# A change to a kernel

A Trainium2 kernel in raw Bass. Each change is traced through the code before it is run; then its result is given, and at the end why.

## The inputs

From the reference program:

~~~python
kernel_name = 'mk_adj_resnorm_d2_adj_r2_a782b7'
_drawn_inputs = setup_inputs
def setup_inputs(seed: int=0):
    np.random.seed(seed)
    _w = jnp.asarray
    def _rec_inputs():
        import jax
        import jax.numpy as jnp
        _gk = jax.random.key(seed)
        x = -0.0002928 + 1 * jax.random.normal(jax.random.fold_in(_gk, 1), (2048, 512), jnp.float32)
        _a = jax.random.bernoulli(jax.random.fold_in(_gk, 2), 0.00390625, (2048, 2048))
        _af = _a.astype(jnp.float32)
        adj = _af
        return (x, adj)
    x, adj = _rec_inputs()
    def _L0_gnn_setup():
        import jax, jax.numpy as jnp
        import numpy as np
        N = 2048
        D_IN = 512
        H = 16
        DH = D_IN // H
        ALPHA = 0.2
        MASK_VAL = -65500.0
        key = jax.random.key(seed)
        ks = jax.random.split(key, 7)
        x = jax.random.normal(ks[0], (N, D_IN), dtype=jnp.float32)
        adj = jax.random.randint(ks[1], (N, N), 0, 2).astype(jnp.float32)
        s = 1.0 / np.sqrt(D_IN)
        W_seq = jax.random.normal(ks[2], (D_IN, D_IN), dtype=jnp.float32) * s
        a1 = jax.random.normal(ks[3], (DH,), dtype=jnp.float32) / np.sqrt(DH)
        a2 = jax.random.normal(ks[4], (DH,), dtype=jnp.float32) / np.sqrt(DH)
        W_out = jax.random.normal(ks[5], (D_IN, D_IN), dtype=jnp.float32) * s
        b_out = jax.random.normal(ks[6], (D_IN,), dtype=jnp.float32) * 0.01
        return {'x': x, 'adj': adj, 'W_seq': W_seq, 'a1': a1, 'a2': a2, 'W_out': W_out, 'b_out': b_out}
    _L0_gnn_all = _L0_gnn_setup()
    _L0_gnn_in = {k: v for k, v in _L0_gnn_all.items() if k in ('W_seq', 'a1', 'a2', 'W_out', 'b_out')}
    del _L0_gnn_all
    def _L1_gnn_setup():
        import jax, jax.numpy as jnp
        import numpy as np
        N = 4096
        D = 512
        def adjacent_mat(adj):
            adj = adj + jnp.eye(adj.shape[0], dtype=adj.dtype)
            deg = jnp.sum(adj, axis=1)
            dinv = jnp.where(deg > 0, deg ** (-0.5), 0.0).astype(adj.dtype)
            return dinv[:, None] * adj * dinv[None, :]
        key = jax.random.key(seed)
        k1, k2 = jax.random.split(key)
        x = jax.random.normal(k1, (N, D), dtype=jnp.float32)
        Coefficient2 = 1e-08 * jnp.ones((N, N), dtype=jnp.float32)
        A = jax.random.uniform(k2, (N, N), dtype=jnp.float32)
        return {'x': x, 'Coefficient2': Coefficient2, 'A': A}
    _L1_gnn_all = _L1_gnn_setup()
    _L1_gnn_in = {k: v for k, v in _L1_gnn_all.items() if k in ()}
    del _L1_gnn_all
    return {'x': x, 'adj': adj, 'L0_gnn_W_seq': _L0_gnn_in['W_seq'], 'L0_gnn_a1': _L0_gnn_in['a1'], 'L0_gnn_a2': _L0_gnn_in['a2'], 'L0_gnn_W_out': _L0_gnn_in['W_out'], 'L0_gnn_b_out': _L0_gnn_in['b_out']}
def setup_inputs(seed=0):
    import zlib
    import numpy as np
    out = dict(_drawn_inputs(seed))
    spreads = {}
    factors = {}
    for name, (base, spread) in spreads.items():
        noise = np.random.default_rng([zlib.crc32(name.encode()), seed]).standard_normal(out[name].shape)
        drawn = base * np.exp(spread * noise) if base else spread * noise
        out[name] = jnp.asarray(drawn.astype(out[name].dtype))
    for name, factor in factors.items():
        out[name] = (out[name] * factor).astype(out[name].dtype)
    return out
~~~

## The kernel

This version passes the check below. Parts that the changes do not touch are left out, as marked.

~~~python
import concourse.bass as bass
from concourse import mybir
from contextlib import ExitStack
N, D, H = 2048, 512, 16
P = 128
NB = N // P
KB = D // P
# ... lines 8 to 36 stand in the diff
OWN_AT = [0, 2]
CUT_AT = [4, 5, 6, 7, 9]
AHEAD = 3
QCUTS = [0, 4, 8, 12, 14, NB]
Q = len(QCUTS) - 1
EARLY = KB - 1
# ... lines 43 to 47 left out
XCUTS = [0, 1, 2, 4, 8, 12, NB]
# ... lines 49 to 68 left out
def build(nc, x, x_turned, adj, w_seq, a1, a2, w_out, b_out, out):
    ctx = ExitStack()
    with ctx:
        def sb(name, shape, dt):
            return ctx.enter_context(nc.sbuf_tensor(name, shape, dt))
        def sem(name):
            return ctx.enter_context(nc.semaphore(name))
        K = 1024
        NST = 4
        adjT = sb("adjT", [P, NB, N], u8)
        S8 = sb("S8", [P, NB, N], u8)
        big = sb("big", [P, 64 * K], u8)
# ... lines 81 to 104 stand in the diff
        degp = sb("degp", [P, NB, 4], fp32)
        deg = sb("deg", [P, NB], fp32)
        dinv = sb("dinv", [P, NB], fp32)
        stats = sb("stats", [P, 2, 6], fp32)
        mv = sb("mv", [P, 4, 2], fp32)
        rstd = sb("rstd", [P, 4], fp32)
        G8 = big[:, 0:32 * K].rearrange("p (b n) -> p b n", b=NB)
        stage = big[:, 32 * K:64 * K].bitcast(fp32).rearrange("p (s n) -> p s n", s=NST)
        spare = vals[:, 1, :, :].rearrange("p b c -> p (b c)")
# ... lines 114 to 116 left out
        xT = seq[:, :, :, :].rearrange("p b h c -> p b (h c)")[:, :, 0:D].rearrange("p b (k i) -> p b k i", k=KB)
        W = rows[:, 1, :].rearrange("p (k n) -> p k n", k=KB)
# ... lines 119 to 121 left out
        masks = big[:, :].rearrange("p (s b n) -> p s b n", s=2, b=NB)
        z16 = big[:, 0:32 * K].bitcast(fp16).rearrange("p (b s n) -> p b s n", b=NB, s=2)
        r16 = big[:, 32 * K:64 * K].bitcast(fp16).rearrange("p (b s n) -> p b s n", b=NB, s=2)
        WO = big[:, 32 * K:40 * K].bitcast(fp32).rearrange("p (k n) -> p k n", k=KB)
# ... lines 126 to 130 left out
        vf = vals[:, :, :, :].rearrange("p s b c -> p (s b c)")[:, 0:6 * K].bitcast(fp32)
# ... lines 132 to 134 left out
        hid = seq[:, :, :, :].rearrange("p b h c -> p b (h c)")[:, :, 0:D]
        x1 = hid
        s_steps, s_rest = s_schedule()
# ... lines 138 to 144 stand in the diff
        bias_in = sem("bias_in")
        x_in = [sem(f"x_in{k}") for k in range(len(XCUTS) - 1)]
        adj_in = [sem(f"adj_in{k}") for k in range(NST)]
        consts = sem("consts")
# ... lines 149 to 164 left out
        s_ok = sem("s_ok")
# ... lines 166 to 168 left out
        prep = sem("prep")
# ... lines 170 to 174 left out
        e_in = sem("e_in")
        e_ok = sem("e_ok")
        scal_ok = sem("scal_ok")
        rows_in = [sem(f"rows_in{k}") for k in range(2)]
        act_masked = sem("act_masked")
# ... lines 180 to 192 stand in the diff
        deg_r = sem("deg_r")
        deg_ok = sem("deg_ok")
        wo_in = sem("wo_in")
# ... lines 196 to 220 left out
        block = ctx.enter_context(nc.Block())
# ... lines 222 to 224 left out
        def times_a(engine, s, done):
            engine.tensor_tensor(wtmp[:, s, :, :].rearrange("p k (h d) -> p (k h) d", d=DH),
                                 W.rearrange("p k (h d) -> p (k h) d", d=DH),
                                 a12[:, s, :].unsqueeze(1).broadcast_to((P, KB * H, DH)),
                                 ALU.mult).then_inc(done, 1)
# ... lines 230 to 232 left out
        def _(sp):
            def load_x(q):
                b0, b1 = XCUTS[q], XCUTS[q + 1]
                sp.dma_start(xT[:, b0:b1, :, :].rearrange("p b k i -> p b (k i)"), x_turned[:, b0:b1, :])\
# ... lines 237 to 240 left out
            sp.dma_start(a12[:, 0, :], a1.rearrange("(o d) -> o d", o=1).broadcast_to((P, DH))).then_inc(a12_in, 16)
            sp.dma_start(a12[:, 1, :], a2.rearrange("(o d) -> o d", o=1).broadcast_to((P, DH))).then_inc(a12_in, 16)
            for q in range(1, len(XCUTS) - 1):
                load_x(q)
            for b in range(NB):
# ... lines 246 to 249 left out
                if b == ROWS_OUT:
# ... lines 251 to 254 left out
                    sp.dma_start(rows[:, 0, :], a_dram[0:1, :].broadcast_to((P, N))).then_inc(rows_in[0], 16)
            sp.wait_ge(seq_mm, NB)
            sp.dma_start(rows[:, 1, :], a_dram[1:2, :].broadcast_to((P, N))).then_inc(rows_in[1], 16)
            with sp.Fori(0, (H - 2) // 2) as hp:
                for k in range(2):
                    h = hp * 2 + k
                    sp.wait_ge(masked, hp * (2 * NB) + NB * (k + 1))
                    sp.dma_start(rows[:, k, :], a_dram[bass.ds(h + 2, 1), :].broadcast_to((P, N)))\
                      .then_inc(rows_in[k], 16)
            sp.wait_ge(group_done, NG * H)
            sp.dma_start(WO, w_out.rearrange("(k p) n -> p k n", p=P)).then_inc(wo_in, 16)
            sp.dma_start(bias, b_out.rearrange("(o d) -> o d", o=1).broadcast_to((P, D))).then_inc(bias_in, 16)
            sp.wait_ge(group_done, NG * (H + 1))
# ... lines 268 to 273 left out
                sp.dma_start(out_v[b], o_sb[:, b % 2, :]).then_inc(out_done[b % 2], 16)
            for k in range(2):
                sp.wait_ge(out_done[k], 16 * NB // 2)
# ... lines 277 to 285 stand in the diff
            pool.affine_select(out=ident[:, :], in_=ident[:, :], compare_op=ALU.not_equal, fill=1.0,
                               base=0, pattern=[[-1, P]], channel_multiplier=1).then_inc(consts, 1)
            for k in range(KB):
# ... lines 289 to 291 left out
            def fill(b):
                pool.wait_ge(emp, b + 1)
                pool.wait_ge(adj_in[b % NST], 16 * (b // NST + 1))
                if b >= 2:
                    pool.wait_ge(adj_turned, 4 * (b - 1))
                pool.tensor_scalar(adjm[:, b % 2, :], stage[:, b % NST, :], empty[:, b:b + 1], ONE8,
# ... lines 298 to 361 stand in the diff
                    .then_inc(less1, 1)
            less_one(0)
            less_one(1)
            for n in range(2 * NB):
# ... lines 366 to 369 left out
                pool.tensor_scalar(rstd[:, s:s + 1], mv[:, s, 1:2], 1.0, EPS, ALU.mult, ALU.add).then_inc(var_ok, 1)
                pool.wait_ge(var_ok, n + 1)
                pool.tensor_tensor(rstd[:, s:s + 1], rstd[:, s:s + 1], chalf[:, 0:1], ALU.pow).then_inc(rstd_ok, 1)
        @block.scalar
        def _(act):
            def halve(b):
                act.wait_ge(adj_in[b % NST], 16 * (b // NST + 1))
                act.activation(G8[:, b, :].bitcast(fp8), stage[:, b % NST, :], ACT.Copy, scale=0.5,
                               accum_out=rsum[:, b:b + 1], saturate=False).then_inc(g_ok, 1)
            def adjt_out(b, c):
                act.wait_ge(adj_turned, 4 * b + c + 1)
                act.activation(adjT[:, 4 * c:4 * c + 4, b * P:(b + 1) * P].bitcast(fp8),
                               pb[2 + c][:, :].rearrange("p (j n) -> p j n", j=4),
                               ACT.Copy, saturate=False).then_inc(adjT_act, 1)
            def seq_out(b):
                act.wait_ge(seq_mm, b + 1)
                act.activation(seq[:, b, :, 0:DH], pb[b % 2][:, :].rearrange("p (h d) -> p h d", h=H),
                               ACT.Copy).then_inc(seq_ok, 1)
            for c in range(4):
                act.wait_ge(abrow_mm, c + 1)
                act.activation(abrow[:, c * CH:(c + 1) * CH], pb[4 + c][0:2 * H, :], ACT.Copy).then_inc(abrow_ok, 1)
                if c < AHEAD:
                    halve(c)
            for b in range(FIRST):
                seq_out(b)
# ... lines 395 to 413 stand in the diff
                            adjt_out(r, c)
                        if kind == "adj" and c == 2 and r + AHEAD < NB:
                            halve(r + AHEAD)
                seq_out(b)
                if b >= len(TURNED) - 1:
                    if compared == 0:
                        act.wait_ge(adjm_ok, NB)
                        act.wait_ge(adj_turned, 4 * NB)
                        act.wait_ge(rows_in[0], 16)
                    for _ in range((COMPS0 + [0] * NB)[b - len(TURNED) + 1]):
                        compare(1, compared, 0)
                        compared += 1
# ... lines 426 to 445 stand in the diff
                    act.wait_ge(o_mm, b - 1)
                act.activation(hT[:, b % 2, k0:k1, :],
                               pb[b % 2][:, k0 * P:k1 * P].rearrange("p (k n) -> p k n", k=k1 - k0),
                               ACT.Copy).then_inc(hT_ok, 1)
            def expo(b):
# ... lines 451 to 453 left out
                act.activation(t2[:, b % 2, :], t1[:, b % 4, :], ACT.Exp).then_inc(ex_ok, 1)
            def z_high(b):
                act.wait_ge(x1_ok, b + 1)
                act.activation(z16[:, b, 0, :], x1[:, b, :], ACT.Copy, scale=dinv[:, b:b + 1]).then_inc(z_hi_ok, 1)
            def lowpart(n, dst):
                act.wait_ge(lo32_ok, n + 1)
                act.activation(dst, t3[:, n % 2, :], ACT.Copy, scale=LOW).then_inc(part_ok, 1)
            for b in range(2):
                turn(b, b + 1, 0, EARLY)
            for b in range(2):
                turn(b, b + 3, EARLY, KB)
# ... lines 465 to 473 left out
            def lowsum(n):
# ... lines 475 to 477 left out
                act.activation(t2[:, n % 2, :], pb[bank_of(n) + 1][:, :], ACT.Copy, scale=1.0 / LOW)\
# ... lines 479 to 485 left out
        def _(dve):
# ... lines 487 to 490 left out
            for s, product in ((1, wmul), (0, wmul1)):
                dve.wait_ge(product, 1)
# ... lines 493 to 501 stand in the diff
                dve.scalar_tensor_tensor(G8[:, b, b * P:(b + 1) * P].bitcast(fp8), ident[:, :], 0.5,
                                         G8[:, b, b * P:(b + 1) * P].bitcast(fp8),
                                         ALU.mult, ALU.add, saturate=False).then_inc(g_done, 1)
            for b in range(AHEAD - 1):
                halved(b)
            def maximum():
                ab_v = pb[7][:, :].rearrange("p (b s h) -> p b s h", s=2, h=H)
                dve.wait_ge(ab_mm, 1)
                dve.tensor_copy(up[:, :, :], ab_v[:, :, 0, :]).then_inc(ab_ok, 1)
# ... lines 511 to 514 left out
                dve.tensor_scalar(negb[:, :, :], bcol[:, :, :], -1.0, None, ALU.mult).then_inc(prep, 1)
            def top_of():
                dve.wait_ge(top_turned, 1)
                dve.tensor_reduce(top[:, 0:1], pb[6][0:H, 0:P], axis=AX.X, op=ALU.max).then_inc(top_ok, 1)
                dve.wait_ge(top_ok, 1)
                dve.tensor_scalar(top[:, 1:1 + H], ident[0:H, 0:H], top[:, 0:1], None, ALU.mult).then_inc(top_ok, 1)
            def less_max():
                dve.wait_ge(top_mm, 1)
                dve.tensor_copy(bmax[:, :], pb[6][:, P:P + H]).then_inc(bmax_ok, 1)
                dve.wait_ge(bmax_ok, 1)
# ... lines 525 to 533 stand in the diff
                                pb[2 + c][:, :].rearrange("p (j n) -> p j n", j=4),
                                saturate=False).then_inc(adjT_dve, 1)
            def s_out(n, r, c, bank):
                dve.wait_ge(s_turned, n + 1)
                dve.scalar_tensor_tensor(S8[:, r, c * CH:(c + 1) * CH].bitcast(fp8), bank[:, :], 1.0,
                                         G8[:, r, c * CH:(c + 1) * CH].bitcast(fp8), ALU.mult, ALU.add,
                                         accum_out=degp[:, r, c:c + 1], saturate=False).then_inc(s_ok, 1)
            def own_compare(slot, t, h):
                dve.tensor_scalar(masks[:, slot, t, :], rows[:, 1 - slot, :], negb[:, t, bass.ds(h, 1)],
                                  ONE8, ALU.is_gt, ALU.mult).then_inc(dve_cmp, 1)
            def cut(slot, t):
                m = masks[:, slot, t, :].bitcast(u32)
                dve.tensor_tensor(m, m, adjT[:, t, :].bitcast(u32), ALU.bitwise_and).then_inc(masked, 1)
            n = own = cuts = 0
            for b in range(FIRST, NB):
                if b == MAX_AT:
                    maximum()
                if b == LESS_AT:
# ... lines 552 to 558 stand in the diff
                for k, small in enumerate(beside(b, todo)):
                    for kind, r, c in small:
                        if kind == "s":
                            s_out(n, r, c, pb[s_bank(n)])
                            n += 1
                        elif c % 2:
# ... lines 565 to 570 left out
                    if quarter == 0:
                        dve.wait_ge(rows_in[0], 16)
# ... lines 573 to 575 left out
                    if quarter in OWN_AT:
                        own_compare(1, NACT0 + own, 0)
                        own += 1
                    if quarter in CUT_AT:
                        dve.wait_ge(act_masked, cuts + 1)
# ... lines 581 to 593 stand in the diff
                    own_compare(slot, nact + s, h)
                dve.wait_ge(act_masked, acts + (s + 1))
                cut(slot, s)
# ... lines 597 to 609 stand in the diff
                dve.wait_ge(act_masked, t + 1)
                cut(1, t)
# ... lines 612 to 651 stand in the diff
            def stat(n, src):
                dve.wait_ge(mv_ok, n)
# ... lines 654 to 658 left out
            def elu(b):
# ... lines 660 to 662 left out
                dve.scalar_tensor_tensor(e, e, 1.0, xres[:, b % 2, :], ALU.min, ALU.add).then_inc(elu_ok, 1)
                dve.wait_ge(elu_ok, b + 1)
                dve.scalar_tensor_tensor(t, t, 0.0, e, ALU.max, ALU.add).then_inc(res_ok, 1)
                dve.wait_ge(res_ok, b + 1)
                stat(b, t)
            def left_over(n, src, scal, high):
                if n >= 2:
                    dve.wait_ge(part_ok, n - 1)
                dve.scalar_tensor_tensor(t3[:, n % 2, :], src, scal, high, ALU.mult, ALU.subtract)\
                   .then_inc(lo32_ok, 1)
            def norm(b):
                dve.wait_ge(rstd_ok, b + 1)
                dve.tensor_scalar(x1[:, b, :], t1[:, b % 4, :], mv[:, b % 4, 0:1], rstd[:, b % 4:b % 4 + 1],
                                  ALU.subtract, ALU.mult).then_inc(x1_ok, 1)
# ... lines 677 to 681 left out
            dve.wait_ge(prep, 4)
# ... lines 683 to 697 left out
            for b in range(NB):
                total(b)
                dve.tensor_scalar(r16[:, b, 0, :], t1[:, b % 4, :], dinv[:, b:b + 1], None, ALU.mult).then_inc(hi_ok, 1)
                dve.wait_ge(hi_ok, b + 1)
                left_over(NB + b, t1[:, b % 4, :], dinv[:, b:b + 1], r16[:, b, 0, :])
            def scale_out(b):
# ... lines 704 to 707 left out
                dve.tensor_scalar(o_sb[:, b % 2, :], t1[:, n % 4, :], mv[:, n % 4, 0:1],
                                  rstd[:, n % 4:n % 4 + 1], ALU.subtract, ALU.mult).then_inc(o_ok, 1)
            for b in range(NB):
                n = NB + b
                t, part = t1[:, n % 4, :], t2[:, n % 2, :]
# ... lines 713 to 725 left out
        def _(pe):
            i8m = ident8[:, :]
            pe.sem_inc(group_done, NG)
            def project(b, k):
# ... lines 730 to 735 left out
                last = pe.matmul(pb[b % 2][:, :], xT[:, b, k, :], W[:, k, :], start=(k == 0), stop=(k == KB - 1))
                if k == KB - 1:
                    last.then_inc(seq_mm, 1)
            def turn_adj(b, c):
# ... lines 740 to 743 left out
                for j in range(4):
                    jb = 4 * c + j
                    last = pe.matmul(pb[2 + c][:, j * P:(j + 1) * P],
                                     adjm[:, b % 2, jb * P:(jb + 1) * P].bitcast(fp8), i8m,
                                     start=(j == 0), stop=(j == 3), skip_group_check=True)
                last.then_inc(adj_turned, 1)
            def turn_s(n, r, c):
                bank, k = pb[s_bank(n)], n - s_first
# ... lines 752 to 754 left out
                if k in (4, 5):
                    pe.wait_ge(s_ok, s_first)
                elif k >= 6:
                    pe.wait_ge(s_ok, n - 5)
                elif k < 0 and n >= 2:
                    pe.wait_ge(s_ok, n - 1)
                for j in range(4):
                    last = pe.matmul(bank[:, j * P:(j + 1) * P],
                                     G8[:, 4 * c + j, r * P:(r + 1) * P].bitcast(fp8), i8m,
                                     start=(j == 0), stop=(j == 3), skip_group_check=True)
                last.then_inc(s_turned, 1)
# ... lines 766 to 769 left out
            for c in range(4):
                for b in range(4 * c, 4 * c + 4):
                    if b >= FIRST and b in XCUTS:
                        pe.wait_ge(x_in[XCUTS.index(b)], 16)
                for k in range(KB):
# ... lines 775 to 781 stand in the diff
                    pe.wait_ge(abrow_ok, 2)
                if b == TURN_AT:
                    pe.wait_ge(abrow_ok, 4)
                    for j in range(NB):
                        last = pe.matmul(pb[7][:, j * 2 * H:(j + 1) * 2 * H], abrow[:, j * P:(j + 1) * P],
                                         ident[0:2 * H, 0:2 * H], start=True, stop=True)
                    last.then_inc(ab_mm, 1)
# ... lines 789 to 795 left out
                for k in range(KB):
                    project(b, k)
                    if b == TOP_AT and k == 0:
                        pe.wait_ge(bmax_p, 1)
                        pe.transpose(pb[6][0:H, 0:P], bmaxp[:, :], ident[:, :]).then_inc(top_turned, 1)
                    if b == TOP_AT and k == KB - 1:
                        pe.wait_ge(top_ok, 2)
                        pe.matmul(pb[6][:, P:P + H], ones16[:, :], top[:, 1:1 + H], start=True, stop=True)\
                          .then_inc(top_mm, 1)
                    for kind, r, c in quarters[k]:
                        if kind == "adj":
# ... lines 807 to 815 left out
            pe.wait_ge(adjT_dve, 2 * NB)
            pe.wait_ge(seq_ok, NB)
# ... lines 818 to 850 stand in the diff
                last.then_inc(h_turned, 1)
            def project_out(b, k0, k1):
                for k in range(k0, k1):
                    last = pe.matmul(pb[2 + b % 2][:, :], hT[:, b % 2, k, :], WO[:, k, :],
# ... lines 855 to 870 stand in the diff
                if 2 <= b + 1 < NB:
                    pe.wait_ge(hT_ok, b + 2)
# ... lines 873 to 876 left out
                project_out(b, EARLY if b < 2 else 0, KB)
            def term(n, s, jb, left, right):
                b = n % NB
                last = pe.matmul(pb[bank_of(n) + s][:, :], left[:, jb, b * P:(b + 1) * P].bitcast(fp8),
                                 right[:, jb, s, :], start=(jb == 0), stop=(jb == NB - 1))
                if jb == NB - 1:
                    last.then_inc(p2_mm if s == 0 else p2_mm_low, 1)
            def two_products(n, left, right, ready):
                if n >= 3:
                    pe.wait_ge(p2_sum, n - 2)
                for jb in range(NB):
                    pe.wait_ge(part_ok, ready + jb + 1)
                    for m in (n, n + 1):
                        term(m, 1, jb, left, right)
                        term(m, 0, jb, left, right)
            def product(n, left, right):
                if n >= 4:
                    pe.wait_ge(p2_sum, n - 3)
# ... lines 895 to 901 stand in the diff
                product(n, S8, z16)
            two_products(NB, adjT, r16, NB)
            for n in range(NB + 2, 2 * NB):
                product(n, adjT, r16)
_INS = ["x", "adj", "L0_gnn_W_seq", "L0_gnn_a1", "L0_gnn_a2", "L0_gnn_W_out", "L0_gnn_b_out"]
def kernel(**inputs):
# ... lines 908 to 913 left out
    for name in _INS:
        a = _np.ascontiguousarray(inputs[name])
        arrays[f"in_{name}"] = a
        args.append(nc.dram_tensor(f"in_{name}", a.shape, _mybir.dt.from_np(a.dtype), kind="ExternalInput").ap())
    out = nc.dram_tensor("out_0", (N, D), fp32, kind="ExternalOutput").ap()
    turned = _np.ascontiguousarray(arrays["in_x"].reshape(NB, P, KB, P).transpose(3, 0, 2, 1)).reshape(P, NB, D)
    arrays["in_x_turned"] = turned
    args.insert(1, nc.dram_tensor("in_x_turned", turned.shape, fp32, kind="ExternalInput").ap())
# ... lines 922 to 924 left out
~~~

## The check

Each version is built for the chip and then run in the instruction-level simulator with its race detector on. The run must end, and the outputs must be finite and agree with the reference within bounds. A version can fail by a data race, a semaphore race, a deadlock, NaN or inf, wrong values, a read of memory that it has not written, or a refusal by the build. The simulator fills memory that was never written with NaN and refuses most reads of bytes that still belong to an earlier tile.

## Change 1, to the kernel above

~~~diff
--- before.py
+++ after.py
@@ -8,29 +8,32 @@
 DH = D // H
 C = DH + 1
 CH = 512
-IPB = 2
+IPB = 4
 NG = NB // IPB
 VC = 2 * C
 GC = 2 * VC
-LAG = 3
-NACT = 9
+IW = CH // IPB
+NACT = 11
 NDVE = NB - NACT
 NACT0 = 12
 NDVE0 = NB - NACT0
 LOW = 2.0 ** 11
+VLOW = 2.0 ** 7
 VSCALE = 64.0
 EPS = 1e-5
 ALPHA = 0.2
 fp32 = mybir.dt.float32
 fp16 = mybir.dt.float16
 fp8 = mybir.dt.float8e4
+fp8w = mybir.dt.float8e5
 u8 = mybir.dt.uint8
 i8 = mybir.dt.int8
 u32 = mybir.dt.uint32
 ALU = mybir.AluOpType
 ACT = mybir.ActivationFunctionType
 AX = mybir.AxisListType
-ONE8 = 56.0
+ONE8 = 8.0
+ADJ1 = 2.0 ** -6
 SPS = 8
 SPS_END = 6
 COMPS0 = [3, 3, 2]
@@ -81,24 +84,21 @@
         seq = sb("seq", [P, NB, H, C], fp32)
         rows = sb("rows", [P, 2, N], fp32)
         vals = sb("vals", [P, 2, NB, 3 * VC], fp16)
-        R = sb("R", [P, NB, 2, C], fp32)
+        Rl = sb("Rl", [P, NB, C], fp32)
         Nm = sb("Nm", [P, NB, C], fp32)
-        Wt = sb("Wt", [P, NB, C], fp32)
-        ones16 = sb("ones16", [H, P], fp32)
+        Wt = sb("Wt", [P, NB, 2, C], fp32)
         up = sb("up", [P, NB, H], fp32)
         bcol = sb("bcol", [P, NB, H], fp32)
         negb = sb("negb", [P, NB, H], fp32)
         vv = sb("vv", [P, 2, NB, H], fp32)
         ident = sb("ident", [P, P], fp32)
         ident8 = sb("ident8", [P, P], fp8)
-        low = sb("low", [P, 2, IPB, 2, C], fp32)
         recip = sb("recip", [P, NB], fp32)
-        cneg1 = sb("cneg1", [P, NB], fp32)
         chalf = sb("chalf", [P, NB], fp32)
-        cfac = sb("cfac", [P, 3], fp32)
         bmax = sb("bmax", [P, H], fp32)
         bmaxp = sb("bmaxp", [P, H], fp32)
         top = sb("top", [H, 1 + H], fp32)
+        ones16 = sb("ones16", [H, P], fp32)
         rsum = sb("rsum", [P, NB], fp32)
         empty = sb("empty", [P, NB], fp32)
         full = sb("full", [P, NB], fp32)
@@ -138,7 +138,10 @@
         s_first = sum(len(todo) for todo, _ in s_steps[:len(TURNED)])
         def s_bank(n):
             return 6 + n % 2 if n < s_first else 2 + (n - s_first) % 6
-        pb = [ctx.enter_context(nc.psum_tensor(f"pb{k}", [P, CH], fp32)) for k in range(8)]
+        psum = ctx.enter_context(nc.psum_tensor("pb", [P, 8, CH], fp32))
+        pb = [psum[:, k, :] for k in range(8)]
+        def sums(k, part):
+            return psum[:, NG * k:NG * (k + 1), :].rearrange("p b (i w) -> p (b i) w", i=IPB)[:, :, part * C:(part + 1) * C]
         a_dram = nc.dram_tensor("a_rows", (H, N), fp32, kind="Internal").ap()
         w_in = [sem(f"w_in{k}") for k in range(KB)]
         a12_in = sem("a12_in")
@@ -180,13 +183,17 @@
         dve_cmp = sem("dve_cmp")
         masked = sem("masked")
         built = sem("built")
-        vals1_ok = sem("vals1_ok")
+        weighted_ok = sem("weighted_ok")
+        high_ok = sem("high_ok")
+        rest_ok = sem("rest_ok")
         vals_ok = sem("vals_ok")
         group_done = sem("group_done")
         low_ok = sem("low_ok")
-        banks_free = sem("banks_free")
-        r_free = sem("r_free")
-        fin = sem("fin")
+        low_read = sem("low_read")
+        scaled_ok = sem("scaled_ok")
+        banks_read = sem("banks_read")
+        recip_ok = sem("recip_ok")
+        hid_ok = sem("hid_ok")
         last_sums = sem("last_sums")
         last_recip = sem("last_recip")
         last_ok = sem("last_ok")
@@ -277,9 +284,6 @@
         @block.gpsimd
         def _(pool):
             pool.memset(ident[:, :], 0.0).then_inc(consts, 1)
-            pool.memset(cneg1[:, :], -1.0).then_inc(consts, 1)
-            for k, value in enumerate((1.0, LOW, -1.0)):
-                pool.memset(cfac[:, k:k + 1], value).then_inc(consts, 1)
             pool.memset(chalf[:, :], -0.5).then_inc(consts, 1)
             pool.memset(ones16[:, :], 1.0).then_inc(consts, 1)
             pool.wait_ge(consts, 1)
@@ -298,64 +302,36 @@
                                    ALU.add, ALU.mult).then_inc(adjm_ok, 1)
             for b in range(NB):
                 fill(b)
-            def factor(k, blocks, columns):
-                return cfac[:, k:k + 1].unsqueeze(1).broadcast_to((P, blocks, columns))
-            def build_values(h, before, slot, j0, j1, last=None):
+            def first_values(before, j0, j1):
                 n, nb = before, j1 - j0
-                w, dst = Wt[:, j0:j1, :], vals[:, slot, j0:j1, :]
-                for kind in (1, 0):
-                    c0 = 0 if kind == 0 else 2 * VC
-                    if kind == 0 and last is None:
-                        pool.wait_ge(built, n)
-                    elif kind == 0:
-                        pool.wait_ge(vals1_ok, last)
-                    pool.tensor_tensor(w, seq[:, j0:j1, bass.ds(h, 1), :],
-                                       vv[:, kind, j0:j1, bass.ds(h, 1)].broadcast_to((P, nb, C)),
+                w, t, dst = Wt[:, j0:j1, 0, :], Wt[:, j0:j1, 1, :], vals[:, 0, j0:j1, :]
+                for kind in (0, 1):
+                    c0 = kind * C
+                    pool.wait_ge(built, n)
+                    pool.tensor_tensor(w, seq[:, j0:j1, 0, :], vv[:, kind, j0:j1, 0:1].broadcast_to((P, nb, C)),
                                        ALU.mult).then_inc(built, 1)
                     pool.wait_ge(built, n + 1)
-                    pool.tensor_tensor(dst[:, :, c0:c0 + C], w, factor(0, nb, C), ALU.mult).then_inc(built, 1)
+                    pool.tensor_scalar(dst[:, :, c0:c0 + C], w, 1.0 / VLOW, None, ALU.mult).then_inc(built, 1)
                     pool.wait_ge(built, n + 2)
-                    pool.tensor_tensor(w, w, dst[:, :, c0:c0 + C], ALU.subtract).then_inc(built, 1)
+                    pool.tensor_scalar(t, dst[:, :, c0:c0 + C], VLOW, None, ALU.mult).then_inc(built, 1)
                     pool.wait_ge(built, n + 3)
-                    pool.tensor_tensor(dst[:, :, c0 + C:c0 + VC], w, factor(1, nb, C), ALU.mult)\
-                        .then_inc(vals1_ok if last is not None and kind == 1 else built, 1)
-                    n = n + (3 if last is not None and kind == 1 else 4)
+                    pool.tensor_tensor(dst[:, :, VC + c0:VC + c0 + C], w, t, ALU.subtract).then_inc(built, 1)
+                    n += 4
                 pool.wait_ge(built, n)
-                pool.tensor_tensor(dst[:, :, VC:2 * VC], dst[:, :, 2 * VC:3 * VC], factor(2, nb, VC),
-                                   ALU.mult).then_inc(built if last is None else vals_ok, 1)
-            def finish(h, groups, before, frees):
-                pool.wait_ge(banks_free, groups)
-                pool.tensor_tensor(R[:, :, 1, :], R[:, :, 1, :],
-                                   up[:, :, bass.ds(h, 1)].broadcast_to((P, NB, C)), ALU.mult).then_inc(fin, 1)
-                pool.wait_ge(fin, before + 1)
-                pool.tensor_tensor(Nm[:, :, :], R[:, :, 0, :], R[:, :, 1, :], ALU.add).then_inc(r_free, 1)
-                pool.wait_ge(r_free, frees)
-                pool.tensor_tensor(recip[:, :], Nm[:, :, DH], cneg1[:, :], ALU.pow).then_inc(fin, 1)
-                pool.wait_ge(fin, before + 2)
-                pool.tensor_tensor(hid[:, :, bass.ds(h * DH, DH)], Nm[:, :, 0:DH],
-                                   recip[:, :].unsqueeze(2).broadcast_to((P, NB, DH)), ALU.mult).then_inc(fin, 1)
-            pool.sem_inc(r_free, 1)
-            pool.wait_ge(scal_ok, 1)
+                pool.tensor_scalar(dst[:, :, GC:GC + VC].rearrange("p b (s c) -> p b s c", s=2),
+                                   dst[:, :, 0:GC].rearrange("p b (s k c) -> p b s k c", s=2, k=2)[:, :, :, 1, :],
+                                   -1.0, None, ALU.mult).then_inc(built, 1)
+            pool.wait_ge(scal_ok, 2)
             for q in range(Q):
                 j0, j1 = QCUTS[q], QCUTS[q + 1]
                 pool.wait_ge(seq_ok, j1)
                 pool.memset(seq[:, j0:j1, :, DH:C], 1.0).then_inc(ones_in, 1)
                 pool.wait_ge(ones_in, q + 1)
-                build_values(0, 9 * q, 0, j0, j1, 1 if q == Q - 1 else None)
-            b0 = 9 * Q - 2
-            with pool.Fori(0, H // 2 - 1) as hp:
-                for k in range(2):
-                    pool.wait_ge(vals_ok, hp * 2 + (k + 1))
-                    pool.wait_ge(group_done, hp * (2 * NG) + NG * (k + 1))
-                    build_values(hp * 2 + (k + 1), hp * 14 + (b0 + 7 * k), (k + 1) % 2, 0, NB,
-                                 hp * 2 + (k + 2))
-                    finish(hp * 2 + k, hp * (2 * NG) + (8 + NG * (k + 1)), hp * 6 + 3 * k, hp * 2 + (k + 2))
+                first_values(9 * q, j0, j1)
+            pool.wait_ge(built, 9 * Q)
+            pool.sem_inc(vals_ok, 1)
             pool.wait_ge(deg_r, 1)
             pool.tensor_tensor(dinv[:, :], deg[:, :], chalf[:, :], ALU.pow).then_inc(deg_ok, 1)
-            pool.wait_ge(vals_ok, H - 1)
-            pool.wait_ge(group_done, NG * (H - 1))
-            build_values(H - 1, b0 + 7 * (H - 2), 1, 0, NB, H)
-            finish(H - 2, 8 + NG * (H - 1), 3 * (H - 2), H)
             def less_one(b):
                 pool.wait_ge(xres_in[b % 2], 16 * (b // 2 + 1))
                 pool.tensor_scalar(xres[:, b % 2, :], xres[:, b % 2, :], -1.0, 1.0, ALU.add, ALU.mult)\
@@ -395,19 +371,21 @@
             def compare(slot, t, h):
                 act.activation(masks[:, slot, t, :].bitcast(i8), rows[:, 1 - slot, :], ACT.Sign,
                                bias=negb[:, t, bass.ds(h, 1)], scale=-1.0).then_inc(act_masked, 1)
-            def lows(n, g):
-                act.wait_ge(group_done, n + (NG + 1))
-                act.wait_ge(banks_free, n + 7)
-                act.activation(low[:, g % 2], pb[g][:, 0:IPB * GC].rearrange(
-                    "p (i k s c) -> p i k s c", i=IPB, k=2, s=2)[:, :, :, 1, :], ACT.Copy,
-                    scale=1.0 / LOW).then_inc(low_ok, 1)
+            def late(k, heads):
+                act.wait_ge(group_done, (heads + 1) * NG)
+                act.wait_ge(low_read, heads)
+                act.activation(Rl[:, :, :], sums(k, 2), ACT.Copy, scale=1.0 / VLOW).then_inc(low_ok, 1)
+            def last_late(k, g):
+                blocks = slice(IPB * g, IPB * (g + 1))
+                act.wait_ge(group_done, H * NG + g + 1)
+                act.activation(Rl[:, blocks, :], sums(k, 2)[:, blocks, :], ACT.Copy, scale=1.0 / VLOW).then_inc(low_ok, 1)
             compared = 0
             for b in range(FIRST, NB):
                 if b == EXP_AT:
                     act.wait_ge(e_in, 1)
                     act.activation(vv[:, 0, :, :], bcol[:, :, :], ACT.Exp).then_inc(e_ok, 1)
                     act.activation(vv[:, 1, :, :], bcol[:, :, :], ACT.Exp, scale=ALPHA).then_inc(e_ok, 1)
-                    act.activation(up[:, :, :], Wt[:, :, 0:H], ACT.Exp, scale=ALPHA - 1.0).then_inc(e_ok, 1)
+                    act.activation(up[:, :, :], Wt[:, :, 0, 0:H], ACT.Exp, scale=ALPHA - 1.0).then_inc(e_ok, 1)
                 for k, small in enumerate(beside(b, s_steps[b][0])):
                     for kind, r, c in small:
                         if kind == "adj" and c % 2 == 0:
@@ -426,20 +404,20 @@
             for t in range(compared, NACT0):
                 compare(1, t, 0)
             act.wait_ge(s_ok, 4 * NB)
-            def head(h, n, k, next_rows, last):
-                if not last:
-                    act.wait_ge(rows_in[(k + 1) % 2], next_rows)
-                    act.wait_ge(group_done, n + NG)
-                for t in range(NG + LAG):
-                    if t < NACT and not last:
-                        compare(k, t, h + 1)
-                    if t >= LAG:
-                        lows(n + (t - LAG), t - LAG)
+            def head(h, k, next_rows):
+                act.wait_ge(rows_in[(k + 1) % 2], next_rows)
+                for t in range(NACT):
+                    compare(k, t, h + 1)
+            act.wait_ge(group_done, NG)
+            head(0, 0, 16)
             with act.Fori(0, H // 2 - 1) as hp:
-                head(hp * 2, hp * (2 * NG), 0, hp * 16 + 16, False)
-                head(hp * 2 + 1, hp * (2 * NG) + NG, 1, hp * 16 + 32, False)
-            head(H - 2, NG * (H - 2), 0, 16 * (H // 2), False)
-            head(H - 1, NG * (H - 1), 1, 0, True)
+                for k, h0 in ((1, 1), (0, 2)):
+                    late(1 - k, hp * 2 + h0)
+                    head(hp * 2 + h0, k, hp * 16 + 16 * (1 + (h0 + 1) // 2))
+            late(0, H - 1)
+            act.wait_ge(low_read, H)
+            for g in range(NG):
+                last_late(1, g)
             def turn(b, count, k0, k1):
                 act.wait_ge(h_turned, count)
                 if b >= 2:
@@ -493,9 +471,9 @@
                 dve.tensor_reduce(wab[:, :, s * H:(s + 1) * H],
                                   wtmp[:, s, :, :].rearrange("p k (h d) -> p k h d", d=DH),
                                   axis=AX.X, op=ALU.add).then_inc(wab_ok, 1)
-            dve.wait_ge(consts, 8)
+            dve.wait_ge(consts, 4)
             dve.tensor_copy(ident8[:, :], ident[:, :], saturate=False).then_inc(consts, 1)
-            dve.wait_ge(consts, 9)
+            dve.wait_ge(consts, 5)
             def halved(b):
                 dve.wait_ge(g_ok, b + 1)
                 dve.tensor_scalar(empty[:, b:b + 1], rsum[:, b:b + 1], 0.0, None, ALU.is_equal).then_inc(emp, 1)
@@ -525,9 +503,9 @@
                 bm = bmax[:, :].unsqueeze(1).broadcast_to((P, NB, H))
                 dve.wait_ge(prep, 1)
                 dve.tensor_tensor(bcol[:, :, :], bcol[:, :, :], bm, ALU.subtract).then_inc(prep, 1)
-                dve.tensor_tensor(Wt[:, :, 0:H], up[:, :, :], bm, ALU.add).then_inc(prep, 1)
+                dve.tensor_tensor(Wt[:, :, 0, 0:H], up[:, :, :], bm, ALU.add).then_inc(prep, 1)
                 dve.wait_ge(prep, 3)
-                dve.tensor_scalar(Wt[:, :, 0:H], Wt[:, :, 0:H], 0.0, None, ALU.max).then_inc(e_in, 1)
+                dve.tensor_scalar(Wt[:, :, 0, 0:H], Wt[:, :, 0, 0:H], 0.0, None, ALU.max).then_inc(e_in, 1)
             def adjt_out(b, c):
                 dve.wait_ge(adj_turned, 4 * b + c + 1)
                 dve.tensor_copy(adjT[:, 4 * c:4 * c + 4, b * P:(b + 1) * P].bitcast(fp8),
@@ -552,7 +530,9 @@
                     less_max()
                 if b == SCALE_AT:
                     dve.wait_ge(e_ok, 3)
-                    dve.tensor_scalar(vv[:, :, :, :], vv[:, :, :, :], VSCALE, None, ALU.mult).then_inc(scal_ok, 1)
+                    for kind, sign in ((0, 1.0), (1, -1.0)):
+                        dve.tensor_scalar(vv[:, kind, :, :], vv[:, kind, :, :], sign * VSCALE * VLOW, None,
+                                          ALU.mult).then_inc(scal_ok, 1)
                 todo, have = s_steps[b]
                 if todo:
                     dve.wait_ge(g_done, have)
@@ -581,13 +561,15 @@
                         cut(1, cuts)
                         cuts += 1
             dve.wait_ge(emp, NB)
-            dve.tensor_scalar(full[:, :], empty[:, :], -1.0, 1.0, ALU.mult, ALU.add).then_inc(prep, 1)
+            dve.tensor_scalar(full[:, :], empty[:, :], -1.0 / ADJ1, 1.0 / ADJ1, ALU.mult, ALU.add).then_inc(prep, 1)
             for r, c in s_rest:
                 s_out(n, r, c, pb[s_bank(n)])
                 n += 1
             dve.wait_ge(s_ok, 4 * NB)
             dve.tensor_reduce(deg[:, :], degp[:, :, :], axis=AX.X, op=ALU.add).then_inc(deg_r, 1)
-            dve.sem_inc(banks_free, 8)
+            dve.sem_inc(low_read, 1)
+            dve.sem_inc(banks_read, 2)
+            dve.sem_inc(hid_ok, 1)
             def slot_step(slot, s, h, acts, cmps, nact=NACT):
                 own = s < NB - nact
                 if own:
@@ -597,13 +579,59 @@
                 if own:
                     dve.wait_ge(dve_cmp, cmps + (s + 1))
                     cut(slot, nact + s)
-            def take(n, g, head_no):
-                if g == 0:
-                    dve.wait_ge(r_free, head_no)
-                dve.wait_ge(low_ok, n + 1)
-                hi = pb[g][:, 0:IPB * GC].rearrange("p (i k s c) -> p i k s c", i=IPB, k=2, s=2)[:, :, :, 0, :]
-                dve.tensor_tensor(R[:, IPB * g:IPB * (g + 1), :, :], hi, low[:, g % 2], ALU.add)\
-                   .then_inc(banks_free, 1)
+            def weighted(h):
+                dve.tensor_tensor(Wt[:, :, :, :], seq[:, :, bass.ds(h, 1), :].broadcast_to((P, NB, 2, C)),
+                                  vv[:, :, :, bass.ds(h, 1)].rearrange("p k b o -> p b k o").broadcast_to((P, NB, 2, C)),
+                                  ALU.mult).then_inc(weighted_ok, 1)
+            def high(slot, heads):
+                dve.wait_ge(weighted_ok, heads)
+                dve.tensor_scalar(vals[:, slot, :, 0:VC], Wt[:, :, :, :].rearrange("p b k c -> p b (k c)"), 1.0 / VLOW,
+                                  None, ALU.mult).then_inc(high_ok, 1)
+            def rest(slot, heads):
+                dve.wait_ge(high_ok, heads)
+                dve.scalar_tensor_tensor(vals[:, slot, :, VC:GC], vals[:, slot, :, 0:VC], -VLOW,
+                                         Wt[:, :, :, :].rearrange("p b k c -> p b (k c)"),
+                                         ALU.mult, ALU.add).then_inc(rest_ok, 1)
+            def negated(slot, heads):
+                dve.wait_ge(rest_ok, heads)
+                dve.tensor_scalar(vals[:, slot, :, GC:GC + VC].rearrange("p b (s c) -> p b s c", s=2),
+                                  vals[:, slot, :, 0:GC].rearrange("p b (s k c) -> p b s k c", s=2, k=2)[:, :, :, 1, :],
+                                  -1.0, None, ALU.mult).then_inc(vals_ok, 1)
+            def joined(k, heads):
+                dve.wait_ge(group_done, (heads + 1) * NG)
+                dve.wait_ge(low_ok, heads)
+                dve.wait_ge(hid_ok, heads)
+                dve.tensor_tensor(Nm[:, :, :], sums(k, 1), Rl[:, :, :], ALU.add).then_inc(low_read, 1)
+            def scaled(h, heads):
+                dve.wait_ge(low_read, heads + 1)
+                dve.tensor_tensor(Nm[:, :, :], Nm[:, :, :], up[:, :, bass.ds(h, 1)].broadcast_to((P, NB, C)),
+                                  ALU.mult).then_inc(scaled_ok, 1)
+            def whole(k, heads):
+                dve.wait_ge(scaled_ok, heads)
+                dve.tensor_tensor(Nm[:, :, :], sums(k, 0), Nm[:, :, :], ALU.add).then_inc(banks_read, 1)
+            def inverse(heads):
+                dve.wait_ge(banks_read, heads + 2)
+                dve.reciprocal(recip[:, :], Nm[:, :, DH]).then_inc(recip_ok, 1)
+            def divided(h, heads):
+                dve.wait_ge(recip_ok, heads)
+                dve.tensor_tensor(hid[:, :, bass.ds(h * DH, DH)], Nm[:, :, 0:DH],
+                                  recip[:, :].unsqueeze(2).broadcast_to((P, NB, DH)), ALU.mult).then_inc(hid_ok, 1)
+            def values(h, slot, made):
+                weighted(h)
+                high(slot, made)
+                rest(slot, made)
+                negated(slot, made)
+            def finish_and_values(h, heads, slot):
+                dve.wait_ge(rest_ok, heads - 1)
+                weighted(h + 1)
+                joined(slot, heads - 1)
+                scaled(h - 1, heads - 1)
+                high(slot, heads)
+                whole(slot, heads - 1)
+                rest(slot, heads)
+                inverse(heads - 1)
+                negated(slot, heads)
+                divided(h - 1, heads - 1)
             for s in range(own, NDVE0):
                 own_compare(1, NACT0 + s, 0)
             for t in range(cuts, NACT0):
@@ -612,40 +640,45 @@
             for s in range(NDVE0):
                 dve.wait_ge(dve_cmp, s + 1)
                 cut(1, NACT0 + s)
-            def last_step(g):
-                if g == 0:
-                    dve.wait_ge(fin, 3 * (H - 1))
+            def head(h, k, next_rows, acts, cmps):
+                dve.wait_ge(rows_in[(k + 1) % 2], next_rows)
+                for s in range(NACT):
+                    slot_step(k, s, h + 1, acts, cmps)
+            dve.wait_ge(vals_ok, 1)
+            dve.wait_ge(group_done, NG)
+            values(1, 1, 1)
+            head(0, 0, 16, NACT0, NDVE0)
+            with dve.Fori(0, H // 2 - 1) as hp:
+                for k, h0 in ((1, 1), (0, 2)):
+                    finish_and_values(hp * 2 + h0, hp * 2 + h0 + 1, 1 - k)
+                    head(hp * 2 + h0, k, hp * 16 + 16 * (1 + (h0 + 1) // 2),
+                         hp * (2 * NACT) + (NACT0 + NACT * h0), hp * (2 * NDVE) + (NDVE0 + NDVE * h0))
+            def last_group(g, h, k):
                 blocks = slice(IPB * g, IPB * (g + 1))
-                dve.wait_ge(banks_free, 8 + NG * (H - 1) + g + 1)
-                dve.tensor_tensor(R[:, blocks, 1, :], R[:, blocks, 1, :],
-                                  up[:, blocks, H - 1:H].broadcast_to((P, IPB, C)), ALU.mult).then_inc(last_sums, 1)
+                done = NG * h + g + 1
+                dve.wait_ge(low_ok, H + g)
+                dve.wait_ge(group_done, NG + done)
+                dve.tensor_tensor(Nm[:, blocks, :], sums(k, 1)[:, blocks, :], Rl[:, blocks, :], ALU.add)\
+                   .then_inc(last_sums, 1)
                 dve.wait_ge(last_sums, 2 * g + 1)
-                dve.tensor_tensor(Nm[:, blocks, :], R[:, blocks, 0, :], R[:, blocks, 1, :], ALU.add)\
-                   .then_inc(last_sums, 1)
-            def head(h, hn, n, k, next_rows, acts, cmps, last):
-                if not last:
-                    dve.wait_ge(rows_in[(k + 1) % 2], next_rows)
-                    dve.wait_ge(group_done, n + NG)
-                for s in range(NG + LAG):
-                    if s < NACT and not last:
-                        slot_step(k, s, h + 1, acts, cmps)
-                    if s >= LAG:
-                        take(n + (s - LAG), s - LAG, hn)
-                        if last:
-                            last_step(s - LAG)
-            with dve.Fori(0, H // 2 - 1) as hp:
-                head(hp * 2, hp * 2 + 1, hp * (2 * NG), 0, hp * 16 + 16,
-                     hp * (2 * NACT) + NACT0, hp * (2 * NDVE) + NDVE0, False)
-                head(hp * 2 + 1, hp * 2 + 2, hp * (2 * NG) + NG, 1, hp * 16 + 32,
-                     hp * (2 * NACT) + (NACT0 + NACT), hp * (2 * NDVE) + (NDVE0 + NDVE), False)
-            head(H - 2, H - 1, NG * (H - 2), 0, 16 * (H // 2), NACT0 + NACT * (H - 2),
-                 NDVE0 + NDVE * (H - 2), False)
-            head(H - 1, H, NG * (H - 1), 1, 0, 0, 0, True)
-            dve.wait_ge(last_sums, 2 * NG)
+                dve.tensor_tensor(Nm[:, blocks, :], Nm[:, blocks, :], up[:, blocks, h:h + 1].broadcast_to((P, IPB, C)),
+                                  ALU.mult).then_inc(last_sums, 1)
+                dve.wait_ge(last_sums, 2 * g + 2)
+                dve.tensor_tensor(Nm[:, blocks, :], sums(k, 0)[:, blocks, :], Nm[:, blocks, :], ALU.add)\
+                   .then_inc(last_ok, 1)
+            joined(0, H - 1)
+            scaled(H - 2, H - 1)
+            whole(0, H - 1)
+            inverse(H - 1)
+            divided(H - 2, H - 1)
+            dve.wait_ge(hid_ok, H)
+            for g in range(NG):
+                last_group(g, H - 1, 1)
+            dve.wait_ge(last_ok, NG)
             dve.reciprocal(recip[:, :], Nm[:, :, DH]).then_inc(last_recip, 1)
             dve.wait_ge(last_recip, 1)
             dve.tensor_tensor(hid[:, :, (H - 1) * DH:H * DH], Nm[:, :, 0:DH],
-                              recip[:, :].unsqueeze(2).broadcast_to((P, NB, DH)), ALU.mult).then_inc(last_ok, 1)
+                              recip[:, :].unsqueeze(2).broadcast_to((P, NB, DH)), ALU.mult).then_inc(hid_ok, 1)
             def lin(b):
                 dve.wait_ge(o_mm, b + 1)
                 dve.tensor_tensor(t1[:, b % 4, :], pb[2 + b % 2][:, :], bias, ALU.add).then_inc(t_ok, 1)
@@ -775,7 +808,7 @@
                     last = pe.matmul(pb[4 + c][0:2 * H, :], wab[:, k, :], xT[:, 4 * c:4 * c + 4, k, :],
                                      start=(k == 0), stop=(k == KB - 1))
                 last.then_inc(abrow_mm, 1)
-            pe.wait_ge(consts, 9)
+            pe.wait_ge(consts, 5)
             n = 0
             for b in range(FIRST, NB):
                 if b == FIRST:
@@ -818,33 +851,36 @@
             def gate(bank, clear):
                 pe.matmul(bank[:, CH - 1:CH], adjT[:, 0, 0:2 * P].bitcast(fp16), adjT[:, 0, 0:2].bitcast(fp16),
                           start=clear, stop=True, skip_group_check=True)
-            def head(n, k, hn, tiles):
+            def head(heads, k, tiles):
                 slot = 1 - k
-                pe.wait_ge(vals1_ok, hn)
+                pe.wait_ge(vals_ok, heads)
+                pe.wait_ge(banks_read, heads)
                 for g in range(NG):
-                    pe.wait_ge(banks_free, n + (g + 1))
-                    gate(pb[g], True)
+                    bank = pb[NG * k + g]
+                    gate(bank, True)
                     for i in range(IPB):
                         ib = IPB * g + i
                         for jb in range(NB):
-                            pe.matmul(pb[g][:, i * GC + VC:(i + 1) * GC],
-                                      adjT[:, jb, ib * P:(ib + 1) * P].bitcast(fp8),
-                                      vals[:, k, jb, GC:GC + VC], start=False, stop=False, skip_group_check=True)
-                pe.wait_ge(vals_ok, hn)
+                            pe.matmul(bank[:, i * IW + C:i * IW + C + VC],
+                                             adjT[:, jb, ib * P:(ib + 1) * P].bitcast(fp8),
+                                             vals[:, k, jb, GC:GC + VC], start=False, stop=False, skip_group_check=True)
                 pe.wait_ge(masked, tiles)
-                gate(pb[0], False)
+                gate(pb[NG * k], False)
                 for g in range(NG):
+                    bank = pb[NG * k + g]
                     for i in range(IPB):
                         ib = IPB * g + i
                         for jb in range(NB):
-                            last = pe.matmul(pb[g][:, i * GC:(i + 1) * GC],
-                                             masks[:, slot, jb, ib * P:(ib + 1) * P].bitcast(fp8),
-                                             vals[:, k, jb, 0:GC], start=False, stop=(jb == NB - 1),
-                                             skip_group_check=True)
+                            mask = masks[:, slot, jb, ib * P:(ib + 1) * P]
+                            pe.matmul(bank[:, i * IW:i * IW + VC], mask.bitcast(fp8), vals[:, k, jb, 0:VC],
+                                      start=False, stop=False, skip_group_check=True)
+                            last = pe.matmul(bank[:, i * IW:i * IW + VC], mask.bitcast(fp8w), vals[:, k, jb, VC:GC],
+                                             start=False, stop=(jb == NB - 1), skip_group_check=True)
                     last.then_inc(group_done, 1)
+            pe.wait_ge(s_ok, 4 * NB)
             with pe.Fori(0, H // 2) as hp:
-                head(hp * (2 * NG), 0, hp * 2 + 1, hp * (2 * NB) + NB)
-                head(hp * (2 * NG) + NG, 1, hp * 2 + 2, hp * (2 * NB) + 2 * NB)
+                head(hp * 2 + 1, 0, hp * (2 * NB) + NB)
+                head(hp * 2 + 2, 1, hp * (2 * NB) + 2 * NB)
             def turn_h(b, k0, k1):
                 for k in range(k0, k1):
                     last = pe.transpose(pb[b % 2][:, k * P:(k + 1) * P], hid[:, b, k * P:(k + 1) * P], ident[:, :])
@@ -855,16 +891,15 @@
                                      start=(k == 0), stop=(k == KB - 1))
                 if k1 == KB:
                     last.then_inc(o_mm, 1)
-            pe.wait_ge(banks_free, 8 + NG * (H - 1) + 4)
-            pe.wait_ge(fin, 3 * (EARLY * P // DH))
+            pe.wait_ge(banks_read, 2 + (H - 1))
+            pe.wait_ge(hid_ok, 1 + EARLY * P // DH)
             for b in range(2):
                 turn_h(b, 0, EARLY)
             pe.wait_ge(wo_in, 16)
             for b in range(2):
                 pe.wait_ge(hT_ok, b + 1)
                 project_out(b, 0, EARLY)
-            pe.wait_ge(fin, 3 * (H - 1))
-            pe.wait_ge(last_ok, 1)
+            pe.wait_ge(hid_ok, 1 + H)
             for b in range(2):
                 turn_h(b, EARLY, KB)
             for b in range(NB):
@@ -895,7 +930,6 @@
                 for s in (1, 0):
                     for jb in range(NB):
                         term(n, s, jb, left, right)
-            pe.wait_ge(banks_free, 8 + NG * H)
             two_products(0, S8, z16, 0)
             pe.wait_ge(t_ok, NB)
             for n in range(2, NB):
~~~

### Trace

**Step 1. The hunks in order.**
- Constants: `IPB` 2→4, so NG = 4. IW = 128, NACT = 11, NDVE = 5, NACT0 = 12, NDVE0 = 4. `VLOW`, `fp8w` and `ADJ1` are new; `ONE8` goes 56→8.
- SBUF: `R`, `low`, `cneg1`, `cfac` go; `Rl` comes; `Wt` doubles; `ones16` moves.
- PSUM: one tensor `[P, 8, CH]`, `pb[k]` as views, and `sums(k, part)`.
- Semaphores: `banks_free`, `r_free`, `fin`, `vals1_ok` are replaced by ten or so others.
- Pool: four fewer constants, `first_values` for head 0 only; later heads leave Pool.
- ACT: `late`, `last_late`, new `head` loop.
- DVE: `consts` counts, `Wt` indexing, two `vv` scalings, `full` scaled, value building, finishing, last groups.
- PE: `consts` 5, new `head` with two bank halves and two fp8 readings of a mask, new waits at the tail.

**Step 2. Space.** C = 33. Removed: R 4224, low 1056, cneg1 64, cfac 12 bytes. Added: Rl 2112, Wt 2112. The net is −1132 bytes. PSUM is 8 × 2 KiB, exactly the partition.

**Step 3. What does byte 8 mean?** As e4m3, 0x08 is exponent 1, mantissa 0: 2^-6 = `ADJ1`. As e5m2 it is exponent 2: 2^-13. `fill` writes (adj+empty)·8 as u8. The turn multiplies by 1.0, and the copy to fp8 keeps 2^-6, a normal number. ACT's Sign gives 0xFF or 0x01 (or 0); ANDed with 0x08 these give 8 or 0. `own_compare` writes 8 or 0. All masks are consistent.

**Step 4. Do the scales agree?** `high` = W/128 and `rest` = W − 128·high. The mask product is 2^-6·high + 2^-13·rest = 2^-13·W. The third slice is −high1, −rest1: with `(s k c)` and k=1 it picks columns 33..66 and 99..132. Through adjT, −rest1 carries 2^-6, and ACT's `1.0 / VLOW` makes it 2^-13. `vv[:,1]` is negated, so part 1 plus `Rl` is (adj − mask) times the positive weight; `scaled` applies `up` and `whole` adds part 0. The factor 8192·2^-13 = 1 cancels in the quotient anyway. High stays at the old 64·w, so fp16 range is unchanged; rest is below about 2^-4·|high|. No overflow.

**Step 5. Column layout in a bank.** Block i starts at 128i. The adj product writes 33..99, the mask product 0..66. `gate` writes column 511, which is block 3's 127, outside every part. The clearing gate opens the bank. Columns 0..33 are then overwritten by the first mask matmul; 33..66 accumulate because their bits were set by the adj pass; 66..99 hold adj alone. This follows the written-bits rule on the Trainium skill's PSUM page. Columns 66..99 never receive `stop=True`, but that page says `last_mm` has no effect on hardware, and the calls carry `skip_group_check=True`. How the check regards it is not printed.

**Step 6. `sums` and operand legality.** Bank stride 512 equals 4·128, so `(b i)` is one stride of 128 with 16 steps. `pb[k]` slices remain inside one bank for matmuls. The advanced-details page says one instruction may read several PSUM banks. `joined` and `whole` each have one PSUM input and one SBUF input, within the limit. `weighted` has free dims 16, 2, 33 with zero strides on inputs only, and output of 3 free dims. Pool touches SBUF only; its single-op `tensor_scalar` into fp16 is new there, and no printed rule is broken.

**Step 7. Startup counts.** `consts`: ident, chalf, ones16, affine_select = 4, then ident8 = 5; both waits match. `scal_ok` reaches 2 and Pool waits for 2. `first_values` gives 9 per quarter; inner waits n..n+4, then n+4..n+8. After `built` 9·Q, Pool increments `vals_ok` to 1. DVE's `negated` raises it only after waiting for 1, so the two sources are ordered. `Wt` passes from ACT's reader to Pool through e_ok 3 → scal_ok 2, and from Pool to DVE through vals_ok.

**Step 8. First trip, DVE.** `values(1,1,1)` leaves weighted, high, rest at 1 and vals_ok at 2. `head(0,0,16,12,4)`: rows[1], masks slot 0, act counts 13..23, own counts 5..9; 11 + 5 cuts make 16. Slot 0 overlays G8, and s_ok 4·NB was awaited by DVE and ACT.
Trip hp=0, h0=1: slot 0, heads 2. It waits rest_ok 1 before overwriting Wt. `joined(0,1)` waits group_done 8 (4 initial + 4), low_ok 1, hid_ok 1; low_read becomes 2. `scaled` needs 2. `high(0,2)` overwrites vals slot 0 after head 0 is complete. `whole` makes banks_read 3; `rest` needs high_ok 2; `inverse` needs 3; `negated` makes vals_ok 3; `divided` makes hid_ok 2.
The next `joined(1,2)` waits hid_ok 2, which protects both Nm and recip.

**Step 9. PE and ACT beside it.** PE heads 1 and 2 pass on banks_read 2. Head 3 reuses banks 0–3 and waits for 3, hence for `whole`, which follows `joined`, which follows ACT's `late`. Could ACT and DVE meet in a bank? `late(1,2)` reads banks 4–7 while DVE can be at most in `whole(0,1)` on 0–3. `Rl` is rewritten only after low_read 2. ACT overwrites masks slot 1 only after group_done 8.

**Step 10. Rows and counts.** h0=1: rows_in[0] ≥ 32, head 2's row; h0=2: rows_in[1] ≥ 32, head 3's. Middle trip hp=3, h0=2 (h=8): acts = 66+12+22 = 100, which is 12 + 8·11. cmps = 30+4+10 = 44 = 4+8·5. Trip hp=6, h0=2: h=14, rows_in[1] ≥ 128, the eighth load. These agree.

**Step 11. Does hid overwrite live seq?** hid head g covers 32g..32g+31, below 33(g+1), so only seq heads ≤ g. Head 0's reads, in Pool's `first_values`, are over by vals_ok 1; the later heads' `weighted` reads are over, by the rest_ok chain.

**Step 12. Tail.** `late(0,15)` waits group_done 64 and low_read 15. `joined(0,15)` lifts low_read to 16, freeing `last_late`. Group g: group_done 65+g, low_ok 16+g, both reached. Group g reads bank 4+g, while of banks 4–7 ACT or PE can be only at later ones. `divided(14)` makes hid_ok 16, awaited before Nm is reused; the final product makes 17.
PE waits banks_read 17 before banks 0–3, and hid_ok 13 for columns 0..383 (12 heads). It then waits 17, which stands behind every read of banks 4–7, so dropping `banks_free, 8 + NG * H` loses nothing. WO goes to masks slot 1 at group_done 64, while the last head reads slot 0.

**Step 13. Phase two.** adjT is now 1/64; `full` is 64·(1−empty). S8 comes from G8 and is unaffected. The lines applying `full` are left out; as a factor on the adjT product it compensates exactly. Waits on `prep` still total the same.

**Step 14. Weighing.** No ordering gap, cycle or scale error was found. The riskiest new access is DVE's multi-bank read beside PE's reuse of the same half, closed by `pe.wait_ge(banks_read, heads)`. Remaining doubt lies in the unseen use of `full`, in builder rules for the new Pool form and in the mixed fp8e5/fp16 matmul. The forecast is a pass.

Verdict before the run: it passes the check (chance of passing: 82 in 100).

### Result

The version passed the check. It also gave the right result on a Trainium2 chip.

## Why change 1 passed

A near version failed with a data race:

~~~text
PsumBankConflict: PSUM bank conflict (core 0): Activation READ(pb) and the earlier PE WRITE(pb) both use PSUM bank 0, partitions 0-31, and nothing orders them: the earlier instruction is PE instruction #897 and engine Activation is only synchronized with PE instructions through #870.
Prior Instruction I-3671 :  PE Matmult out=[dt.float32@pb_set:[[4096, 128], [1, 66]]] in=[dt.float16@vals_set+2442:[[6336, 128], [1, 66]], dt.float8e5@big_set+57344:[[65536, 128], [1, 128]]] start_tensor_calc=False stop_tensor_calc=False tile_size=(128, 128) tile_position=(0, 0) 
[cut]
~~~

From that version to this one (the hunks that bear on the fault; 7 others are left out):

~~~diff
--- before.py
+++ after.py
@@ -189,5 +188,4 @@
         rest_ok = sem("rest_ok")
         vals_ok = sem("vals_ok")
-        adj_done = sem("adj_done")
         group_done = sem("group_done")
         low_ok = sem("low_ok")
@@ -375,7 +373,11 @@
                                bias=negb[:, t, bass.ds(h, 1)], scale=-1.0).then_inc(act_masked, 1)
             def late(k, heads):
-                act.wait_ge(adj_done, heads)
+                act.wait_ge(group_done, (heads + 1) * NG)
                 act.wait_ge(low_read, heads)
                 act.activation(Rl[:, :, :], sums(k, 2), ACT.Copy, scale=1.0 / VLOW).then_inc(low_ok, 1)
+            def last_late(k, g):
+                blocks = slice(IPB * g, IPB * (g + 1))
+                act.wait_ge(group_done, H * NG + g + 1)
+                act.activation(Rl[:, blocks, :], sums(k, 2)[:, blocks, :], ACT.Copy, scale=1.0 / VLOW).then_inc(low_ok, 1)
             compared = 0
             for b in range(FIRST, NB):
@@ -403,16 +405,18 @@
                 compare(1, t, 0)
             act.wait_ge(s_ok, 4 * NB)
-            def head(h, heads, k, next_rows):
+            def head(h, k, next_rows):
                 act.wait_ge(rows_in[(k + 1) % 2], next_rows)
-                act.wait_ge(group_done, heads * NG)
                 for t in range(NACT):
                     compare(k, t, h + 1)
-                    if t == LATE:
-                        late(k, heads)
+            act.wait_ge(group_done, NG)
+            head(0, 0, 16)
             with act.Fori(0, H // 2 - 1) as hp:
-                head(hp * 2, hp * 2 + 1, 0, hp * 16 + 16)
-                head(hp * 2 + 1, hp * 2 + 2, 1, hp * 16 + 32)
-            head(H - 2, H - 1, 0, 16 * (H // 2))
-            late(1, H)
+                for k, h0 in ((1, 1), (0, 2)):
+                    late(1 - k, hp * 2 + h0)
+                    head(hp * 2 + h0, k, hp * 16 + 16 * (1 + (h0 + 1) // 2))
+            late(0, H - 1)
+            act.wait_ge(low_read, H)
+            for g in range(NG):
+                last_late(1, g)
             def turn(b, count, k0, k1):
                 act.wait_ge(h_turned, count)
@@ -652,4 +657,5 @@
                 blocks = slice(IPB * g, IPB * (g + 1))
                 done = NG * h + g + 1
+                dve.wait_ge(low_ok, H + g)
                 dve.wait_ge(group_done, NG + done)
                 dve.tensor_tensor(Nm[:, blocks, :], sums(k, 1)[:, blocks, :], Rl[:, blocks, :], ALU.add)\
@@ -857,8 +862,7 @@
                         ib = IPB * g + i
                         for jb in range(NB):
-                            last = pe.matmul(bank[:, i * IW + C:i * IW + C + VC],
+                            pe.matmul(bank[:, i * IW + C:i * IW + C + VC],
                                              adjT[:, jb, ib * P:(ib + 1) * P].bitcast(fp8),
                                              vals[:, k, jb, GC:GC + VC], start=False, stop=False, skip_group_check=True)
-                last.then_inc(adj_done, 1)
                 pe.wait_ge(masked, tiles)
                 gate(pb[NG * k], False)
~~~

The easiest place to break was ACT's read of the late sums. `late` reads columns 66 to 98 of each 128-column block. The second mask matmul writes columns 0 to 65 of the same block, so the bytes differ but the bank is the same.

The PSUM page decides the case: two engines must be ordered by bank and quadrant, not by address. The message reports exactly that kind of conflict.

The near version waited on `adj_done`, raised after the adjacency products and before the mask products. The printed PE write is 66 columns wide. Its operands, `vals_set+2442` (12·198 + 66) and `big_set+57344` (32768 + 12·2048), are the fp8e5 mask product of block 0 with jb = 12, in bank 0. ACT was ordered only through #870 while #897 wrote.

Here `act.wait_ge(group_done, (heads + 1) * NG)` makes `late(0, 1)` wait for 8: the 4 of `pe.sem_inc(group_done, NG)` and the four groups of the first head. The last head is read group by group at 65 to 68.

In the other direction, PE's `pe.wait_ge(banks_read, heads)` follows `whole`, which follows `joined`, which waits for `low_ok`, so a bank half is not rewritten before ACT and DVE have read it.

The trace in hindsight. Step 12 comes nearest: it gives `group_done` 64 and 65+g for the ACT reads. Step 9 asks about ACT against DVE and about PE's later reuse of a half, but never whether PE's mask products of the same head are over when `late` reads. The riskiest access named was DVE's read, not ACT's.

Step 1, "ten or so": the new semaphores are eight. Step 7, "inner waits n..n+4": for kind 0 they are n to n+3; n+4 is kind 1's first.

Step 13 left the use of `full` open, and step 14 the Pool form and the fp8e5 with fp16 matmul. The passing check and the correct chip result settle these for this kernel. Step 5's doubt about the check of columns without `stop=True` is settled too.

To carry over. When products written at different times share a PSUM bank, check that a reader on another engine waits for the last matmul into that bank and quadrant that does not itself wait for the read, not only for the one that wrote its columns.
